# A change to a kernel

A Trainium2 kernel in raw Bass. Each change is traced through the code before it is run; then its result is given, and at the end why.

## The kernel

This version passes the check below. Parts that the changes do not touch are left out, as marked.

~~~python
import concourse.bass as bass
from concourse import mybir
from contextlib import ExitStack
B, D, H, HD = 4, 256, 16, 16
P = 128
G = D // P
TB = 128
CH = 32
NC = TB // CH
N = B * TB
KC = 4
HIST = KC - 1
E, EG, TOPG, TOPK, SCALING = 32, 4, 2, 8, 2.5
# ... lines 14 to 17 left out
TILE = 256
# ... lines 19 to 21 left out
ALU, ACT, AX = mybir.AluOpType, mybir.ActivationFunctionType, mybir.AxisListType
STEP_MAGIC = 1.5 * 2.0 ** 20
TAKEN = -3.0e38
# ... lines 25 to 32 stand in the diff
        self.used, self.place, self.turn = [0] * len(full), {}, {}
    def take(self, name, i, banks):
        turn = self.turn.get(banks, 0)
# ... lines 36 to 63 left out
def stages(j, NB):
    on = {s: j + ahead for s, ahead in (("A", 2), ("B", 1), ("C", 0), ("P", -1)) if 0 <= j + ahead < NB}
    if "P" in on and on["P"] + 1 in (NB * 11 // 16, NB):
        on["H"] = int(on["P"] + 1 == NB)
    return on
def network_kernel(nc, x, wproj, wo, wdelta, wb_state, wgate, wc_state, wshared, wexp, wquant, sel,
                   ident, heads, mean, drow, brow, gbrow, convw, onorm, alog, bdelta, lower, out):
    T = x.shape[1]
    NB = T // TB
    HALVES = 2
    FIRST = NB * 11 // 16
    NR = 3
    CAP = B * FIRST * TB + TILE
    NTH = [B * TB * blocks * TOPK // TILE + E - 1 for blocks in (FIRST, NB - FIRST)]
    NT = sum(NTH)
# ... lines 79 to 86 left out
    with ExitStack() as ctx:
# ... lines 88 to 90 left out
        def sb1(name, shape, dt=F32):
            return first.enter_context(nc.sbuf_tensor(name, shape, dt))
# ... lines 93 to 109 left out
        place = sb("place", [P, NT, 2])
# ... lines 111 to 131 left out
        conv_w = sb1("conv_w", [P, 3, G, KC])
        x_in = sb1("x_in", [P, NC, D])
        sq = sb1("sq", [P, 2 * G, N])
# ... lines 135 to 147 stand in the diff
        u_sb = sb1("u_sb", [P, D])
        s_sb = sb1("s_sb", [P, G, B, 2 * HD])
        xn = sq[:, 0:G, :].rearrange("p g (c d) -> p (g c) d", d=D)
        xT = sq[:, G:2 * G, :]
# ... lines 152 to 157 left out
        eye = sb1("eye", [P, CH])
        caps = sb1("caps", [P, E])
        m_strict = sb1("m_strict", [P, CH])
        m_incl = sb1("m_incl", [P, CH])
# ... lines 162 to 164 left out
        before = sb1("before", [P, P])
        x_res = sb1("x_res", [P, 2, NC, D])
        o = sb1("o", [P, 2, G, NC, B, 2 * HD])
        sq_o = sb1("sq_o", [P, NC * D])
        oT = sb1("oT", [P, G, N])
        h_s = sb1("h_s", [P, SHARED, N])
        o_rs = sb1("o_rs", [P, NC * H])
        xT1 = sb1("xT1", [P, G, N])
        stats, mv, std, off = ({ph: sb1(f"{name}_{ph}", [P, NC] + tail) for ph in ("pre", "route")}
# ... lines 174 to 188 left out
        silu_s = sq_o[:, 0:N]
# ... lines 190 to 192 left out
        SL = (NTH[1] + LAG - 30) // (FIRST - 2)
# ... lines 194 to 236 left out
        s_var, s_ln, s_std, s_off, s_xn = ({ph: sem(f"{name}_{ph}") for ph in PHASES}
# ... lines 238 to 255 left out
        s_ap = sem("s_ap")
        s_apf = sem("s_apf")
        s_tt = sem("s_tt")
        s_r = sem("s_r")
        s_qs = sem("s_qs")
        s_kt = sem("s_kt")
        s_bv = sem("s_bv")
# ... lines 263 to 266 left out
        s_ku = sem("s_ku")
        s_pu = sem("s_pu")
        s_sev = sem("s_sev")
        s_oev = sem("s_oev")
# ... lines 271 to 310 left out
        CHUNKS = NC * NB
# ... lines 312 to 322 left out
        def _(pe):
# ... lines 324 to 333 left out
            banks, tile_banks = (0, 1, 2), TILE_BANKS
# ... lines 335 to 341 left out
            def pairs(i, c, beside=None):
                pe.wait_ge(s_kne, 2 * (i + 1))
                pe.wait_ge(s_nq, i + 1)
                pe.wait_ge(s_apf, NC * i + c)
# ... lines 346 to 355 left out
                last.then_inc(s_ap, 1)
            def from_state(j, c):
                n = NC * j + c
                pe.wait_ge(s_nq, j + 1)
                pe.wait_ge(s_sev, n + 1)
                if n:
                    pe.wait_ge(s_uev, n)
                    pe.wait_ge(s_oev, n)
# ... lines 364 to 373 left out
                last.then_inc(s_qs, 1)
            def solved(j, c, beside=None):
                n = NC * j + c
                pe.wait_ge(s_rev, n + 1)
                pe.wait_ge(s_tt, 2 * j + c // 2 + 1)
# ... lines 379 to 386 left out
            def to_state(j, c):
                n = NC * j + c
                pe.wait_ge(s_uev, n + 1)
                pe.wait_ge(s_kt, j + 1)
# ... lines 391 to 397 left out
                last.then_inc(s_ku, 1)
            def to_output(j, c):
                n = NC * j + c
                pe.wait_ge(s_uev, n + 1)
                pe.wait_ge(s_apf, n + 1)
# ... lines 403 to 407 left out
                last.then_inc(s_pu, 1)
            def input_turn(i, g):
                pe.wait_ge(s_xn["pre"], i + 1)
                turn_rows("XT", i, xn, g)
            def project(i, *ns):
# ... lines 413 to 421 left out
            def norms(i, *ns):
                for n in ns:
                    bank = into(f"NORM{n}", i)
                    pe.wait_ge(s_sq, 4 * i + n + 1)
                    done(pe.matmul(ps[:, bank, :], ones_head[:], sq[:, n, :], start=True, stop=True), bank)
            def attention(p, *ms):
# ... lines 428 to 435 left out
            def route_turn(p, g):
                pe.wait_ge(s_xn["route"], p + 1)
                turn_rows("RT", p, xn_r[:, p % NR, :, 0:D], g)
            def logits(p):
# ... lines 440 to 442 left out
                for c in range(NC):
                    for k in range(G):
                        last = pe.matmul(ps[:, bank, c * E:(c + 1) * E], xT1[:, k, c * P:(c + 1) * P],
                                         w_gate[:, k, :], start=k == 0, stop=k == G - 1)
                done(last, bank)
            def shared_up(p, name, part, n):
# ... lines 449 to 451 left out
                for k in range(G):
                    at = part * G * EI + k * EI
                    last = pe.matmul(ps[:, bank, :], w_shared[:, n, at:at + EI], xT1[:, k, :],
                                     start=k == 0, stop=k == G - 1)
                done(last, bank)
            def shared_down(p):
# ... lines 458 to 468 left out
            def ranks(p):
                pe.wait_ge(s_took, p + 1)
                bank = into("RK", p)
                pe.matmul(ps[:, bank, 0:NC * E], before[:], took[:].rearrange("p c e -> p (c e)"),
                          start=True, stop=False)
                done(pe.matmul(ps[:, bank, 0:NC * E], ones_all[:], macc[:, 0:NC, :].rearrange("p c e -> p (c e)"),
                               start=False, stop=True), bank)
            def tables(h):
# ... lines 477 to 481 left out
                bank = into("TB", h)
                done(pe.transpose(ps[0:8, bank, 0:P], tab_f[:].rearrange("p w q -> p (w q)"), identity[:]), bank)
                pe.wait_ge(s_diag, h + 1)
# ... lines 485 to 578 stand in the diff
                for k in range(G):
                    for r in range(2):
                        last = pe.transpose(ps[:, bank, k * TILE + r * P:k * TILE + (r + 1) * P],
                                            xt[:, t % NX, r, k * P:(k + 1) * P], identity[:])
                done(last, bank)
            def up_tile(t):
                pe.wait_ge(s_wr[t % NW], 16 * (t // NW + 1))
                ring.emptied(pe, "T", t)
                bank = into("GU", t)
# ... lines 588 to 593 left out
            def down_tile(t):
                ring.emptied(pe, "GU", t)
                bank = into("YT", t)
# ... lines 597 to 600 left out
            def slots(n):
                for _ in range(n):
                    t = next(tiles, None)
                    if t is None:
                        return
                    if t < NT:
                        up_tile(t)
                    if t >= LAG:
# ... lines 609 to 624 stand in the diff
            slots(3)
            route_turn(p, 1)
            route_turn(p, 0)
            slots(1)
            shared_up(p, "SG", 0, 0)
            shared_up(p, "SU", 1, 0)
            shared_up(p, "SG", 0, 1)
            logits(p)
            shared_up(p, "SU", 1, 1)
            slots(4)
            ranks(p)
            for _ in shared_down(p):
                pass
            slots(4)
            tables(1)
            tile_banks = ALONE_BANKS
            slots(NTH[0] - EARLY)
            tile_banks = TILE_BANKS
# ... lines 643 to 654 left out
            def inputs(i):
                bank = into("MB", i)
                for b in range(B):
                    for k in range(G):
                        pe.matmul(ps[quad(b), bank, TB:2 * TB], w_bs[:, k, :],
                                  xT3[:, k, :].rearrange("p (c b t) -> p b c t", c=NC, b=B)[:, b],
                                  start=k == 0, stop=k == G - 1)
            def means(i):
# ... lines 663 to 666 left out
                for b in range(B):
# ... lines 668 to 728 left out
            for i in range(NB):
# ... lines 730 to 750 left out
                if i == FIRST - 2:
                    slots(NT)
# ... lines 753 to 756 left out
        def _(sp):
            for dst, src in constants:
                sp.dma_start(dst, src).then_inc(s_const, 16)
            def load_x(i):
                if i:
                    sp.wait_ge(s_xn["pre"], i)
                for src, dst in by_quadrant(x[:, i * TB:(i + 1) * TB, :], x_in):
                    sp.dma_start(dst, src).then_inc(s_x, 16)
            def load_res(i):
                for src, dst in by_quadrant(x[:, i * TB:(i + 1) * TB, :], x_res[:, i % 2]):
                    sp.dma_start(dst, src).then_inc(s_xres[i % 2], 16)
            def store_res(i):
                sp.wait_ge(s_x1, i + 1)
                sp.dma_start(x1s[i], x_res[:, i % 2].rearrange("p c d -> p (c d)")).then_inc(s_x1st, 16)
                sp.wait_ge(s_x1st, 16 * (i + 1))
# ... lines 772 to 777 left out
            sp.wait_ge(s_init, 1)
            for h in range(HALVES):
                for n in range(E):
                    sp.dma_start(xs[h][E * CAP + n * TILE:E * CAP + (n + 1) * TILE, :]
                                 .rearrange("(p r) d -> p (r d)", r=2), zeros[:]).then_inc(s_zero, 16)
            def clear_end(h, e):
                sp.wait_ge(s_ztab, h + 1)
                at = sp.value_load(ztab[0:1, h, e:e + 1], min_val=0, max_val=ROWS - TILE)
                sp.dma_start(xs[h][bass.ds(at, TILE), :].rearrange("(p r) d -> p (r d)", r=2), zeros[:])\
# ... lines 787 to 789 left out
            for j in range(1, NB):
                if j + 3 < NB:
                    load_x(j + 3)
                if j < NB - 1:
                    store_res(j - 1)
                if j == FIRST + 1:
# ... lines 796 to 805 stand in the diff
            def load_tile(t):
                h, n = (0, t) if t < NTH[0] else (1, t - NTH[0])
                at = sp.value_load(tab[n // P:n // P + 1, h, n % P:n % P + 1], min_val=0, max_val=ROWS - TILE)
                if t >= NX:
                    ring.filled(sp, "T", t - NX)
                    sp.wait_ge(s_route, (t - NX) // 2 + 1)
                sp.dma_start(xt[:, t % NX].rearrange("p r d -> p (r d)"),
# ... lines 813 to 815 left out
                e = sp.value_load(tab[q:q + 1, h, n % P:n % P + 1], min_val=0, max_val=E - 1)
                if t >= NW:
                    ring.filled(sp, "YT", t - NW)
                sp.dma_start(wr[:, t % NW, :], wexp[bass.ds(e, 1), :, :].rearrange("o p w -> p (o w)"))\
                    .then_inc(s_wr[t % NW], 16)
            def slots(n):
                for _ in range(n):
                    t = next(tiles, None)
                    if t is None:
                        return
                    if t == NTH[0]:
                        sp.wait_ge(s_ends[1], 16 * E)
                        scattered(sp, SENT * NB)
                    load_tile(t)
                    if t == EARLY:
                        store_res(NB - 2)
                    if t == EARLY + 8:
                        store_res(NB - 1)
                        for dst, src in later:
                            sp.dma_start(dst, src).then_inc(s_later, 16)
                    if t % 4 == 3 and 0 <= t // 4 - EARLY // 2 < E:
                        clear_end(1, t // 4 - EARLY // 2)
            def load_rows(n):
                if n >= CHUNKS:
# ... lines 840 to 842 left out
                if n == NC * FIRST:
                    slots(NT)
                if n in (0, NC * FIRST):
                    for m in range(NY):
                        sp.wait_ge(s_ys[m], 32 * (-(-(sum(NTH[:h + 1]) - m) // NY)))
                if n >= NG:
                    sp.wait_ge(s_comb, n - NG + 1)
# ... lines 850 to 853 left out
                sp.dma_start(yg[:, n % NG, TOPK, :], x1s[i][:, c * D:(c + 1) * D]).then_inc(s_yg[n % NG], 16)
# ... lines 855 to 857 left out
            tiles = iter(range(NT))
# ... lines 859 to 880 left out
            for n in range(2):
                sp.wait_ge(s_store[n], 64 * NB // 2)
        @block.gpsimd
        def _(pool):
# ... lines 885 to 915 left out
        def _(act):
            CONV_ORDER = (2, 3, 0, 1, 4, 5)
            def root(ph, i):
                nc.scalar.preload_act_table_set(LOG_EXP)
                act.wait_ge(s_var[ph], NC * (i + 1))
                nc.scalar.activation(std[ph][:], mv[ph][:, :, 1], ACT.Ln, bias=eps5_col[:]).then_inc(s_ln[ph], 1)
                act.wait_ge(s_ln[ph], i + 1)
                nc.scalar.activation(std[ph][:], std[ph][:], ACT.Exp, scale=-0.5).then_inc(s_std[ph], 1)
# ... lines 924 to 929 left out
            def input_rows(i):
                act.wait_ge(s_prod, i)
                rows("pre", i, xn, x_in)
            def route_rows(p):
                if p >= NR:
                    scattered(act, SENT * (p - NR + 1))
                rows("route", p, xn_r[:, p % NR, :, 0:D], x_res[:, p % 2])
# ... lines 937 to 948 left out
            def key_halves(i):
                act.wait_ge(s_kn, i + 1)
                if i:
                    act.wait_ge(s_ap, NC * i)
                for e in range(2):
                    nc.scalar.activation(kne[:, e], conv[:, G:2 * G, :], ACT.Copy, scale=par[:, e:e + 1])\
                        .then_inc(s_kne, 1)
            def new_rows(j, c):
                n = NC * j + c
                act.wait_ge(s_pu, n + 1)
                if j >= 2:
                    act.wait_ge(s_oT, j - 1)
                nc.scalar.activation(o[:, j % 2, :, c].rearrange("p g b m -> p g (b m)"),
                                     ps[:, QP, 0:D].rearrange("p (g n) -> p g n", g=G), ACT.Copy).then_inc(s_oev, 1)
            def new_values(j, c):
                n = NC * j + c
                act.wait_ge(s_tr, n + 1)
                if n:
                    act.wait_ge(s_pu, n)
                    act.wait_ge(s_ku, n)
                nc.scalar.activation(u_sb[:], ps[:, RU, D:2 * D], ACT.Copy).then_inc(s_uev, 1)
            def history(i):
                nc.scalar.activation(raw[:, :, :, 0:HIST], raw[:, :, :, TB:TB + HIST], ACT.Copy).then_inc(s_hist, 1)
                act.wait_ge(s_hist, i + 1)
            def raws(i, *ns):
                for n in ns:
                    bank = ring.filled(act, f"PROJ{n}", i)
                    if i:
                        act.wait_ge(s_bv, i)
# ... lines 978 to 982 left out
            def betas(i, *gs):
                act.wait_ge(s_prod, i)
                for g in gs:
                    bank = ring.filled(act, f"PROJ{3 * G + g}", i)
                    nc.scalar.activation(beta[:, g, :].rearrange("p (b c t) -> p b c t", b=B, c=NC),
                                         ps[:, bank, :].rearrange("p (c b t) -> p b c t", c=NC, b=B), ACT.Sigmoid)\
                        .then_inc(s_xe[bank], 1)
            def silus(i, *ns):
                for n in ns:
                    act.wait_ge(s_conv, 6 * i + CONV_ORDER.index(n) + 1)
                    nc.scalar.activation(conv[:, n, :], conv[:, n, :], ACT.Silu).then_inc(s_silu, 1)
                    if n < 2 * G:
                        act.wait_ge(s_silu, 6 * i + n + 1)
                        nc.scalar.activation(sq[:, n, :], conv[:, n, :], ACT.Square).then_inc(s_sq, 1)
            def raised(i, *ns):
                for n in ns:
                    bank = ring.filled(act, f"NORM{n}", i)
                    nc.scalar.activation(sq[:, n, :], ps[:, bank, :], ACT.Relu, bias=less_col[:])\
                        .then_inc(s_xe[bank], 1)
            def norm_logs(i):
# ... lines 1003 to 1008 left out
            def norm_roots(i):
                for n in range(2):
                    act.wait_ge(s_nln, 2 * i + n + 1)
                    nc.scalar.activation(sq[:, G * n:G * n + G, :], sq[:, G * n:G * n + G, :], ACT.Exp,
                                         scale=-0.5).then_inc(s_norm, 1)
            def squares(p):
                act.wait_ge(s_oev, NC * (p + 1))
                if p:
                    ring.emptied(act, "SU1", p - 1)
                nc.scalar.activation(sq_o[:], o[:, p % 2].rearrange("p g c b m -> p (g c b m)"), ACT.Square).then_inc(s_osq, 1)
            def inverses(p):
                nc.scalar.preload_act_table_set(LOG_EXP)
                act.wait_ge(s_ored, p + 1)
                nc.scalar.activation(o_rs[:], o_rs[:], ACT.Ln, bias=eps_col[:], scale=1.0 / HD).then_inc(s_oln, 1)
                act.wait_ge(s_oln, p + 1)
                nc.scalar.activation(o_rs[:], o_rs[:], ACT.Exp, scale=-0.5).then_inc(s_orn, 1)
            def halves(name, i, dst, *gs):
                for g in gs or range(G):
                    empty(f"{name}{g}", i, dst[:, g, :])
            def sigmoids(p):
                bank = ring.filled(act, "LG", p)
                nc.scalar.activation(scores[:], ps[:, bank, 0:NC * E].rearrange("p (c e) -> p c e", c=NC),
                                     ACT.Sigmoid).then_inc(s_xe[bank], 1)
            def gate(p, n):
                if n:
# ... lines 1034 to 1113 stand in the diff
                empty("T", t, xT2[:, t % NH].rearrange("p g n -> p (g n)"))
            def tile_gate(t):
                bank = ring.filled(act, "GU", t)
                if t >= NH:
                    ring.emptied(act, "GU", t - NH)
                nc.scalar.activation(sg2[:, t % NH, :], ps[:, bank, 0:TILE], ACT.Silu).then_inc(s_2s, 1)
            def tile_out(t):
# ... lines 1121 to 1123 left out
                bank = ring.filled(act, "YT", t)
# ... lines 1125 to 1128 left out
            def slots(n):
                for _ in range(n):
                    t = next(tiles, None)
                    if t is None:
                        return
                    if t < NT:
                        tile_gate(t)
                    if t >= LAG:
# ... lines 1137 to 1148 stand in the diff
            route_rows(p)
            halves("RT", p, xT1, 1)
            halves("RT", p, xT1, 0)
            slots(1)
# ... lines 1153 to 1159 stand in the diff
                for dst, src in by_quadrant(out[:, i * TB:(i + 1) * TB, :], x3[:, i % NX3]):
                    act.dma_start(dst, src).then_inc(s_store[i % 2], 16)
            def delta_turns(i):
# ... lines 1163 to 1198 left out
            root("tail", 0)
# ... lines 1200 to 1234 left out
        def _(dve):
# ... lines 1236 to 1312 left out
            V.memset(s_sb[:], 0.0).then_inc(s_sev, 1)
# ... lines 1314 to 1353 left out
            def pre_means(i):
                dve.wait_ge(s_x, 64 * (i + 1))
                norm_stats(x_in, "pre", sA)
            def pre_rows(i):
                offsets("pre", i)
# ... lines 1359 to 1373 left out
            def taps(i, *ns):
                for k in range(HIST):
                    for n in ns:
                        tap(i, n, k)
            def query_rows(i):
                dve.wait_ge(s_norm, 2 * (i + 1))
                if i >= 2:
                    dve.wait_ge(s_r, NC * (i - 1))
                sA.did(V.scalar_tensor_tensor(nq[:, i % 2, 1], conv[:, 0:G, :], HD ** -0.5, sq[:, 0:G, :],
                                              ALU.mult, ALU.mult))
            def key_rows(i):
# ... lines 1385 to 1392 left out
            def new_inputs(i):
                dve.wait_ge(s_silu, 6 * (i + 1))
                V.tensor_tensor(conv[:, 2 * G:3 * G, :], conv[:, 2 * G:3 * G, :], beta[:], ALU.mult)\
                    .then_inc(s_prod, 1)
            def key_tokens(i):
                if i >= 2:
                    dve.wait_ge(s_ku, NC * (i - 1))
                V.transpose(kt[:, i % 2].rearrange("p g b c m -> p (g b c m)"),
                            conv[:, G:2 * G, :].rearrange("p g n -> p (g n)")).then_inc(s_kt, 1)
            def value_tokens(i):
                dve.wait_ge(s_prod, i + 1)
                V.transpose(bv[:, i % 2].rearrange("p g b c m -> p (g b c m)"),
                            conv[:, 2 * G:3 * G, :].rearrange("p g n -> p (g n)")).then_inc(s_bv, 1)
            def pair_tiles(i, c):
                dve.wait_ge(s_ap, NC * i + c + 1)
                if i >= 2:
                    dve.wait_ge(s_pu, NC * (i - 2) + c + 1)
# ... lines 1410 to 1415 left out
                V.tensor_tensor(pt[:, i % 2, c], got[:, :, 1, :], m_incl[:].unsqueeze(1).broadcast_to([P, H, CH]),
                                ALU.mult).then_inc(s_apf, 1)
# ... lines 1418 to 1421 left out
            def solve_diagonal():
                sB.wait(dve)
                flat = tu[:].rearrange("p s i k -> p (s i k)").rearrange("p (s r) -> p s r", s=2)
                sT.did(V.memset(flat[:, :, 0:CH * CH:CH + 1], 1.0))
            def solve(j0, j1):
# ... lines 1427 to 1434 left out
            def solve_back(i):
                sT.wait(dve)
                for s in range(2):
                    if i:
                        dve.wait_ge(s_tr, NC * (i - 1) + 2 * (s + 1))
                    V.transpose(tt[:, s].rearrange("p t u -> p (t u)"), tu[:, s].rearrange("p t u -> p (t u)"))\
                        .then_inc(s_tt, 1)
            def right_side(j, c):
                n = NC * j + c
                dve.wait_ge(s_r, n + 1)
                dve.wait_ge(s_bv, j + 1)
# ... lines 1446 to 1448 left out
            def new_state(j, c):
                n = NC * j + c
                dve.wait_ge(s_ku, n + 1)
                dve.wait_ge(s_qs, n + 1)
                V.tensor_tensor(s_sb[:].rearrange("p g b m -> p (g b) m"),
                                ps[:, ST, 0:D].rearrange("p (n m) -> p n m", m=2 * HD),
                                s_mask[:].unsqueeze(1).broadcast_to([P, G * B, 2 * HD]), ALU.mult).then_inc(s_sev, 1)
            def head_sums(p):
                dve.wait_ge(s_osq, p + 1)
                V.tensor_reduce(o_rs[:], sq_o[:].rearrange("p (n d) -> p n d", d=HD), AX.X, ALU.add)\
                    .then_inc(s_ored, 1)
            def head_norm(p):
# ... lines 1461 to 1469 left out
            def residual(p):
# ... lines 1471 to 1478 left out
            def route_rows(p):
                offsets("route", p)
            def choose(p):
# ... lines 1482 to 1539 left out
            def positions(p):
# ... lines 1541 to 1551 left out
            def weights(p):
# ... lines 1553 to 1565 left out
            def gated(p, n):
                ring.emptied(dve, f"SG{n}", p)
                bank = ring.filled(dve, f"SU{n}", p)
                V.tensor_tensor(h_s[:, n, :], silu_s, ps[:, bank, :], ALU.mult).then_inc(s_xe[bank], 1)
            def shared_rows(p, m):
                dve.wait_ge(s_xn["route"], p + 1)
# ... lines 1572 to 1578 left out
            def tables(h):
# ... lines 1580 to 1616 left out
                t0 = sum(NTH[:h])
                st.did(V.tensor_scalar(place[:, t0:t0 + NTH[h], 0], ps[:, bank, 0:NTH[h]], in_tile[:, 0:1], None,
                                       ALU.add))
                V.tensor_scalar(place[:, t0:t0 + NTH[h], 1], ps[:, bank, 0:NTH[h]], in_tile[:, 1:2], None,
# ... lines 1621 to 1713 stand in the diff
                    dve.wait_ge(s_xt[n % NX], 16 * (n // NX + 1))
                    if n >= NRT:
                        dve.wait_ge(s_ys[n % NY], 32 * ((n - NRT) // NY + 1))
# ... lines 1717 to 1730 left out
            def tile_step(t):
                dve.wait_ge(s_2s, t + 1)
                bank = ring.place["GU", t][0]
                if t >= NH:
                    ring.filled(dve, "YT", t - NH)
                V.tensor_tensor(h2[:, t % NH, :], sg2[:, t % NH, :], ps[:, bank, TILE:2 * TILE], ALU.mult)\
                    .then_inc(s_xe[bank], 1)
            def slots(n):
                for _ in range(n):
                    t = next(tiles, None)
                    if t is None:
                        return
                    if t < NT:
# ... lines 1744 to 1754 stand in the diff
            residual(p)
            route_rows(p)
            weights(p - 1)
            slots(4)
            gated(p, 0)
            gated(p, 1)
            choose(p)
            slots(4)
            positions(p)
            weights(p)
            shared_rows(p, 0)
            shared_rows(p, 1)
            slots(4)
            tables(1)
            slots(2)
            sP.did(V.memset(h_last[:], 0.0))
            for p in range(NB):
                if p == NB - 1:
                    dve.wait_ge(s_later, ALL_LATER)
# ... lines 1774 to 1781 stand in the diff
                if c == 0 and i >= NX3:
                    dve.wait_ge(s_store[i % 2], 64 * ((i - NX3) // 2 + 1))
                rows = yg[:, n % NG].rearrange("p k d -> p (k d)")
# ... lines 1785 to 1871 left out
def kernel(**inputs):
# ... lines 1873 to 1877 left out
    def halves(w):
        return np.ascontiguousarray(w.T.reshape(G, P, -1).transpose(1, 0, 2))
# ... lines 1880 to 1927 left out
~~~

## The check

Each version is built for the chip and then run in the instruction-level simulator with its race detector on. The run must end, and the outputs must be finite and agree with the reference within bounds. A version can fail by a data race, a semaphore race, a deadlock, NaN or inf, wrong values, a read of memory that it has not written, or a refusal by the build. The simulator fills memory that was never written with NaN and refuses most reads of bytes that still belong to an earlier tile.

## Change 1, to the kernel above

~~~diff
--- before.py
+++ after.py
@@ -25,8 +25,10 @@
 LOG_EXP = "natural_log_exp_and_others"
 TILE_BANKS = {"T": (3,), "GU": (4, 5, 6), "YT": (7,)}
 ALONE_BANKS = {"T": (3, 0), "GU": (4, 5, 6, 1), "YT": (7, 2)}
+AMID_BANKS = {"T": (4,), "GU": (5,), "YT": (4,)}
 LAG, LEAD = 3, 3
-EARLY = 16
+AMID = 12
+EARLY = 16 + AMID
 class Ring:
     def __init__(self, full, empty):
         self.full, self.empty = full, empty
@@ -135,13 +137,13 @@
         raw = sb1("raw", [P, 3 * G, B, HIST + TB])
         conv = sb1("conv", [P, 3 * G, N])
         beta = sb1("beta", [P, G, N])
+        kne = sb1("kne", [P, 2, G, N])
+        a_c = sb1("a_c", [P, CH, 2 * H])
+        tmp = sb1("tmp", [P, 2 * 240])
         nq = sb1("nq", [P, 2, 2, G, N])
-        kne = sb1("kne", [P, 2, G, N])
         kt = sb1("kt", [P, 2, G, B, NC, 2 * HD])
         bv = sb1("bv", [P, 2, G, B, NC, 2 * HD])
-        a_c = sb1("a_c", [P, CH, 2 * H])
         tu = sb1("tu", [P, 2, CH, CH])
-        tmp = sb1("tmp", [P, 2 * 240])
         tt = sb1("tt", [P, 2, CH, 2 * H])
         pt = sb1("pt", [P, 2, NC, H, CH])
         r_sb = sb1("r_sb", [P, D])
@@ -485,94 +487,6 @@
                 bank = into("BC", h)
                 done(pe.matmul(ps[:, bank, 0:NQ * P], ones_all[:], diag[:].rearrange("p q n -> p (q n)"),
                                start=True, stop=True), bank)
-            for j in range(-2, NB):
-                on = stages(j, NB)
-                a, b_, p = on.get("A"), on.get("B"), on.get("P")
-                A, Bs, C, Ps = a is not None, b_ is not None, "C" in on, p is not None
-                down = shared_down(j - 2) if j >= 2 else iter(())
-                if C:
-                    from_state(j, 0)
-                if Bs:
-                    pairs(b_, 0, down)
-                if C:
-                    solved(j, 0, down)
-                if Bs:
-                    pairs(b_, 1, down)
-                for _ in down:
-                    pass
-                if Ps:
-                    attention(p, 0)
-                    attention(p, 1)
-                if Bs:
-                    pairs(b_, 2)
-                if C:
-                    to_state(j, 0)
-                if A:
-                    input_turn(a, 0)
-                    input_turn(a, 1)
-                if Bs:
-                    pairs(b_, 3)
-                if Ps:
-                    route_turn(p, 1)
-                if A:
-                    project(a, 2)
-                if C:
-                    to_output(j, 0)
-                if A:
-                    project(a, 3)
-                if C:
-                    from_state(j, 1)
-                if A:
-                    project(a, 0)
-                    project(a, 5)
-                if Ps:
-                    route_turn(p, 0)
-                if A:
-                    project(a, 1)
-                if C:
-                    solved(j, 1)
-                if Ps:
-                    shared_up(p, "SG", 0, 0)
-                if C:
-                    to_state(j, 1)
-                if Ps:
-                    shared_up(p, "SU", 1, 0)
-                if C:
-                    to_output(j, 1)
-                if A:
-                    project(a, 7)
-                    project(a, 4)
-                if Ps:
-                    shared_up(p, "SG", 0, 1)
-                if C:
-                    from_state(j, 2)
-                if Ps:
-                    logits(p)
-                    shared_up(p, "SU", 1, 1)
-                if C:
-                    solved(j, 2)
-                if A:
-                    project(a, 6)
-                if C:
-                    to_state(j, 2)
-                    to_output(j, 2)
-                if A:
-                    norms(a, 0)
-                if C:
-                    from_state(j, 3)
-                if A:
-                    norms(a, 1)
-                    norms(a, 3)
-                    norms(a, 2)
-                if C:
-                    solved(j, 3)
-                if Ps:
-                    ranks(p)
-                if C:
-                    to_output(j, 3)
-                    to_state(j, 3)
-                if "H" in on:
-                    tables(on["H"])
             def turn_tile(t):
                 pe.wait_ge(s_xt[t % NX], 16 * (t // NX + 1))
                 bank = into("T", t)
@@ -609,16 +523,145 @@
                         down_tile(t - LAG)
                     if t + LEAD < NT:
                         turn_tile(t + LEAD)
+            for j in range(-2, NB - 1):
+                on = stages(j, NB)
+                a, b_, p = on.get("A"), on.get("B"), on.get("P")
+                A, Bs, C, Ps = a is not None, b_ is not None, "C" in on, p is not None
+                down = shared_down(j - 2) if j >= 2 else iter(())
+                if C:
+                    from_state(j, 0)
+                if Bs:
+                    pairs(b_, 0, down)
+                if C:
+                    solved(j, 0, down)
+                if Bs:
+                    pairs(b_, 1, down)
+                for _ in down:
+                    pass
+                if Ps:
+                    attention(p, 0)
+                    attention(p, 1)
+                if Bs:
+                    pairs(b_, 2)
+                if C:
+                    to_state(j, 0)
+                if A:
+                    input_turn(a, 0)
+                    input_turn(a, 1)
+                if Bs:
+                    pairs(b_, 3)
+                if Ps:
+                    route_turn(p, 1)
+                if A:
+                    project(a, 2)
+                if C:
+                    to_output(j, 0)
+                if A:
+                    project(a, 3)
+                if C:
+                    from_state(j, 1)
+                if A:
+                    project(a, 0)
+                    project(a, 5)
+                if Ps:
+                    route_turn(p, 0)
+                if A:
+                    project(a, 1)
+                if C:
+                    solved(j, 1)
+                if Ps:
+                    shared_up(p, "SG", 0, 0)
+                if C:
+                    to_state(j, 1)
+                if Ps:
+                    shared_up(p, "SU", 1, 0)
+                if C:
+                    to_output(j, 1)
+                if A:
+                    project(a, 7)
+                    project(a, 4)
+                if Ps:
+                    shared_up(p, "SG", 0, 1)
+                if C:
+                    from_state(j, 2)
+                if Ps:
+                    logits(p)
+                    shared_up(p, "SU", 1, 1)
+                if C:
+                    solved(j, 2)
+                if A:
+                    project(a, 6)
+                if C:
+                    to_state(j, 2)
+                    to_output(j, 2)
+                if A:
+                    norms(a, 0)
+                if C:
+                    from_state(j, 3)
+                if A:
+                    norms(a, 1)
+                    norms(a, 3)
+                    norms(a, 2)
+                if C:
+                    solved(j, 3)
+                if Ps:
+                    ranks(p)
+                if C:
+                    to_output(j, 3)
+                    to_state(j, 3)
+                if "H" in on:
+                    tables(on["H"])
+            j, p = NB - 1, NB - 2
+            tiles = iter(range(NT + LAG))
+            tile_banks = AMID_BANKS
+            down = shared_down(p - 1)
+            from_state(j, 0)
+            solved(j, 0, down)
+            for _ in down:
+                pass
+            pe.wait_ge(s_apf, CHUNKS)
+            for t in range(LEAD):
+                turn_tile(t)
+            attention(p, 0)
+            attention(p, 1)
+            slots(1)
+            to_state(j, 0)
+            slots(2)
+            route_turn(p, 1)
+            to_output(j, 0)
+            from_state(j, 1)
+            route_turn(p, 0)
+            slots(1)
+            solved(j, 1)
+            shared_up(p, "SG", 0, 0)
+            to_state(j, 1)
+            shared_up(p, "SU", 1, 0)
+            slots(1)
+            to_output(j, 1)
+            shared_up(p, "SG", 0, 1)
+            from_state(j, 2)
+            logits(p)
+            shared_up(p, "SU", 1, 1)
+            slots(1)
+            solved(j, 2)
+            to_state(j, 2)
+            to_output(j, 2)
+            slots(2)
+            from_state(j, 3)
+            slots(1)
+            solved(j, 3)
+            to_output(j, 3)
+            to_state(j, 3)
+            slots(1)
+            ranks(p)
+            slots(2)
+            tile_banks = TILE_BANKS
             p = NB - 1
             pe.wait_ge(s_sev, CHUNKS + 1)
-            pe.wait_ge(s_apf, CHUNKS)
             pe.wait_ge(s_uev, CHUNKS)
             pe.wait_ge(s_oev, CHUNKS)
-            tiles = iter(range(NT + LAG))
             for _ in shared_down(p - 1):
                 pass
-            for t in range(LEAD):
-                turn_tile(t)
             slots(2)
             attention(p, 0)
             attention(p, 1)
@@ -796,10 +839,11 @@
                     for e in range(E):
                         clear_end(0, e)
             sp.wait_ge(s_tab, 1)
-            sp.wait_ge(s_ku, CHUNKS)
-            sp.wait_ge(s_pu, CHUNKS)
-            sp.wait_ge(s_oev, CHUNKS)
-            sp.wait_ge(s_sev, CHUNKS + 1)
+            sp.wait_ge(s_ap, CHUNKS)
+            sp.wait_ge(s_kt, NB)
+            sp.wait_ge(s_bv, NB)
+            sp.wait_ge(s_tt, 2 * NB)
+            sp.wait_ge(s_qs, CHUNKS - NC)
             sp.wait_ge(s_zero, 16 * HALVES * E)
             sp.wait_ge(s_ends[0], 16 * E)
             scattered(sp, SENT * FIRST)
@@ -1034,80 +1078,6 @@
                     ring.emptied(act, f"SU{n - 1}", p)
                 empty(f"SG{n}", p, silu_s, ACT.Silu)
             act.wait_ge(s_ready, 1)
-            for j in range(-2, NB):
-                on = stages(j, NB)
-                a, b_, p = on.get("A"), on.get("B"), on.get("P")
-                A, Bs, C, Ps = a is not None, b_ is not None, "C" in on, p is not None
-                if Bs:
-                    key_halves(b_)
-                if Ps:
-                    squares(p)
-                    inverses(p)
-                if A:
-                    root("pre", a)
-                if C:
-                    new_values(j, 0)
-                if A:
-                    input_rows(a)
-                if Ps:
-                    root("route", p)
-                if A:
-                    halves("XT", a, xT, 1)
-                    halves("XT", a, xT, 0)
-                if Ps:
-                    route_rows(p)
-                if C:
-                    new_rows(j, 0)
-                if Ps:
-                    halves("RT", p, xT1, 1)
-                if A:
-                    history(a)
-                    raws(a, 3)
-                    raws(a, 2)
-                    raws(a, 0)
-                if Ps:
-                    halves("RT", p, xT1, 0)
-                if A:
-                    raws(a, 5)
-                    raws(a, 1)
-                if C:
-                    new_values(j, 1)
-                if Ps:
-                    gate(p, 0)
-                if A:
-                    betas(a, 1)
-                if C:
-                    new_rows(j, 1)
-                if A:
-                    silus(a, 0)
-                    raws(a, 4)
-                if Ps:
-                    gate(p, 1)
-                    sigmoids(p)
-                if A:
-                    silus(a, 1)
-                if C:
-                    new_values(j, 2)
-                if A:
-                    betas(a, 0)
-                if C:
-                    new_rows(j, 2)
-                if A:
-                    silus(a, 2)
-                    silus(a, 3)
-                    raised(a, 0)
-                    raised(a, 1)
-                    silus(a, 4)
-                    raised(a, 3)
-                    raised(a, 2)
-                    norm_logs(a)
-                if C:
-                    new_values(j, 3)
-                if A:
-                    norm_roots(a)
-                    silus(a, 5)
-                if C:
-                    new_rows(j, 3)
             def tile_in(t):
                 if t >= NH:
                     ring.filled(act, "GU", t - NH)
@@ -1137,12 +1107,112 @@
                         tile_out(t - LAG)
                     if t + LEAD < NT:
                         tile_in(t + LEAD)
+            for j in range(-2, NB - 1):
+                on = stages(j, NB)
+                a, b_, p = on.get("A"), on.get("B"), on.get("P")
+                A, Bs, C, Ps = a is not None, b_ is not None, "C" in on, p is not None
+                if Bs:
+                    key_halves(b_)
+                if Ps:
+                    squares(p)
+                    inverses(p)
+                if A:
+                    root("pre", a)
+                if C:
+                    new_values(j, 0)
+                if A:
+                    input_rows(a)
+                if Ps:
+                    root("route", p)
+                if A:
+                    halves("XT", a, xT, 1)
+                    halves("XT", a, xT, 0)
+                if Ps:
+                    route_rows(p)
+                if C:
+                    new_rows(j, 0)
+                if Ps:
+                    halves("RT", p, xT1, 1)
+                if A:
+                    history(a)
+                    raws(a, 3)
+                    raws(a, 2)
+                    raws(a, 0)
+                if Ps:
+                    halves("RT", p, xT1, 0)
+                if A:
+                    raws(a, 5)
+                    raws(a, 1)
+                if C:
+                    new_values(j, 1)
+                if Ps:
+                    gate(p, 0)
+                if A:
+                    betas(a, 1)
+                if C:
+                    new_rows(j, 1)
+                if A:
+                    silus(a, 0)
+                    raws(a, 4)
+                if Ps:
+                    gate(p, 1)
+                    sigmoids(p)
+                if A:
+                    silus(a, 1)
+                if C:
+                    new_values(j, 2)
+                if A:
+                    betas(a, 0)
+                if C:
+                    new_rows(j, 2)
+                if A:
+                    silus(a, 2)
+                    silus(a, 3)
+                    raised(a, 0)
+                    raised(a, 1)
+                    silus(a, 4)
+                    raised(a, 3)
+                    raised(a, 2)
+                    norm_logs(a)
+                if C:
+                    new_values(j, 3)
+                if A:
+                    norm_roots(a)
+                    silus(a, 5)
+                if C:
+                    new_rows(j, 3)
+            j, p = NB - 1, NB - 2
+            tiles = iter(range(NT + LAG))
+            squares(p)
+            inverses(p)
+            new_values(j, 0)
+            for t in range(LEAD):
+                tile_in(t)
+            slots(1)
+            root("route", p)
+            slots(1)
+            route_rows(p)
+            slots(1)
+            new_rows(j, 0)
+            halves("RT", p, xT1, 1)
+            halves("RT", p, xT1, 0)
+            slots(1)
+            new_values(j, 1)
+            gate(p, 0)
+            slots(1)
+            new_rows(j, 1)
+            gate(p, 1)
+            sigmoids(p)
+            slots(1)
+            new_values(j, 2)
+            new_rows(j, 2)
+            slots(3)
+            new_values(j, 3)
+            new_rows(j, 3)
+            slots(3)
             p = NB - 1
             squares(p)
             inverses(p)
-            tiles = iter(range(NT + LAG))
-            for t in range(LEAD):
-                tile_in(t)
             slots(2)
             root("route", p)
             slots(3)
@@ -1153,7 +1223,7 @@
             gate(p, 0)
             gate(p, 1)
             sigmoids(p)
-            slots(NTH[0] - 6)
+            slots(NTH[0] - AMID - 6)
             def store(i):
                 ring.emptied(act, "QO0", i)
                 ring.emptied(act, "QO1", i)
@@ -1621,93 +1691,6 @@
                                 ALU.add).then_inc(s_xe[bank], 1)
                 st.wait(dve)
                 ring.emptied(dve, "BC", h)
-            for j in range(-2, NB):
-                on = stages(j, NB)
-                a, b_, p = on.get("A"), on.get("B"), on.get("P")
-                A, Bs, C, Ps = a is not None, b_ is not None, "C" in on, p is not None
-                if C:
-                    right_side(j, 0)
-                if Ps:
-                    head_sums(p)
-                if Bs:
-                    pair_tiles(b_, 0)
-                if Ps:
-                    head_norm(p)
-                if A:
-                    pre_means(a)
-                if Bs:
-                    key_tokens(b_)
-                if j >= 2:
-                    shared_rows(j - 2, 0)
-                if Bs:
-                    pair_tiles(b_, 1)
-                if j >= 2:
-                    shared_rows(j - 2, 1)
-                if A:
-                    pre_rows(a)
-                if Bs:
-                    value_tokens(b_)
-                if Ps:
-                    residual(p)
-                if Bs:
-                    pair_tiles(b_, 2)
-                if C:
-                    new_state(j, 0)
-                if Ps:
-                    route_rows(p)
-                    if p:
-                        weights(p - 1)
-                if Bs:
-                    pair_tiles(b_, 3)
-                    solve_diagonal()
-                    solve(1, 7)
-                    solve(7, 11)
-                if C:
-                    right_side(j, 1)
-                if Bs:
-                    solve(11, 14)
-                if A:
-                    taps(a, 2, 3)
-                if Bs:
-                    solve(14, 16)
-                if C:
-                    new_state(j, 1)
-                if Bs:
-                    solve(16, 19)
-                if Ps:
-                    gated(p, 0)
-                if A:
-                    taps(a, 0, 1)
-                if Bs:
-                    solve(19, 22)
-                if C:
-                    right_side(j, 2)
-                if Bs:
-                    solve(22, 26)
-                if Ps:
-                    gated(p, 1)
-                if A:
-                    taps(a, 4, 5)
-                if C:
-                    new_state(j, 2)
-                if Ps:
-                    choose(p)
-                if C:
-                    right_side(j, 3)
-                if Bs:
-                    solve(26, 31)
-                    solve_back(b_)
-                if Ps:
-                    positions(p)
-                if A:
-                    query_rows(a)
-                if C:
-                    new_state(j, 3)
-                if A:
-                    key_rows(a)
-                    new_inputs(a)
-                if "H" in on:
-                    tables(on["H"])
             def route_tiles(t):
                 st = sR
                 for n in (t, t + 1):
@@ -1744,11 +1727,128 @@
                         tile_step(t)
                     if t % 2 == 0 and t + 2 < NT:
                         route_tiles(t + 2)
-            p = NB - 1
+            for j in range(-2, NB - 1):
+                on = stages(j, NB)
+                a, b_, p = on.get("A"), on.get("B"), on.get("P")
+                A, Bs, C, Ps = a is not None, b_ is not None, "C" in on, p is not None
+                if C:
+                    right_side(j, 0)
+                if Ps:
+                    head_sums(p)
+                if Bs:
+                    pair_tiles(b_, 0)
+                if Ps:
+                    head_norm(p)
+                if A:
+                    pre_means(a)
+                if Bs:
+                    key_tokens(b_)
+                if j >= 2:
+                    shared_rows(j - 2, 0)
+                if Bs:
+                    pair_tiles(b_, 1)
+                if j >= 2:
+                    shared_rows(j - 2, 1)
+                if A:
+                    pre_rows(a)
+                if Bs:
+                    value_tokens(b_)
+                if Ps:
+                    residual(p)
+                if Bs:
+                    pair_tiles(b_, 2)
+                if C:
+                    new_state(j, 0)
+                if Ps:
+                    route_rows(p)
+                    if p:
+                        weights(p - 1)
+                if Bs:
+                    pair_tiles(b_, 3)
+                    solve_diagonal()
+                    solve(1, 7)
+                    solve(7, 11)
+                if C:
+                    right_side(j, 1)
+                if Bs:
+                    solve(11, 14)
+                if A:
+                    taps(a, 2, 3)
+                if Bs:
+                    solve(14, 16)
+                if C:
+                    new_state(j, 1)
+                if Bs:
+                    solve(16, 19)
+                if Ps:
+                    gated(p, 0)
+                if A:
+                    taps(a, 0, 1)
+                if Bs:
+                    solve(19, 22)
+                if C:
+                    right_side(j, 2)
+                if Bs:
+                    solve(22, 26)
+                if Ps:
+                    gated(p, 1)
+                if A:
+                    taps(a, 4, 5)
+                if C:
+                    new_state(j, 2)
+                if Ps:
+                    choose(p)
+                if C:
+                    right_side(j, 3)
+                if Bs:
+                    solve(26, 31)
+                    solve_back(b_)
+                if Ps:
+                    positions(p)
+                if A:
+                    query_rows(a)
+                if C:
+                    new_state(j, 3)
+                if A:
+                    key_rows(a)
+                    new_inputs(a)
+                if "H" in on:
+                    tables(on["H"])
+            j, p = NB - 1, NB - 2
             tiles = iter(range(NT + LAG))
+            right_side(j, 0)
+            head_sums(p)
+            head_norm(p)
             shared_rows(p - 1, 0)
             shared_rows(p - 1, 1)
+            residual(p)
             route_tiles(0)
+            slots(1)
+            new_state(j, 0)
+            route_rows(p)
+            slots(1)
+            weights(p - 1)
+            slots(1)
+            right_side(j, 1)
+            slots(1)
+            new_state(j, 1)
+            gated(p, 0)
+            slots(1)
+            right_side(j, 2)
+            gated(p, 1)
+            slots(1)
+            new_state(j, 2)
+            slots(2)
+            right_side(j, 3)
+            slots(1)
+            choose(p)
+            new_state(j, 3)
+            slots(1)
+            positions(p)
+            slots(2)
+            p = NB - 1
+            shared_rows(p - 1, 0)
+            shared_rows(p - 1, 1)
             head_sums(p)
             head_norm(p)
             slots(2)
@@ -1774,8 +1874,8 @@
                     V.tensor_tensor(d_diag[:], d_diag[:], identity[:].unsqueeze(1).broadcast_to([P, G, P]), ALU.mult)\
                         .then_inc(s_skip, 1)
                     quantize(qa0, qb0, qc0, G * D // QB, sQ, slots).then_inc(s_wqr, 1)
-                slots((NTH[0] - EARLY) // NB)
-            slots((NTH[0] - EARLY) % NB - 6)
+                slots((NTH[0] - EARLY - 6) // NB)
+            slots((NTH[0] - EARLY - 6) % NB)
             def combine(i, c):
                 n = NC * i + c
                 dve.wait_ge(s_yg[n % NG], 32 * (n // NG + 1))
~~~

### Trace

1. Hunks in order.
- Constants: `AMID_BANKS` (T and YT in bank 4, GU in bank 5), `AMID = 12`, `EARLY` 16 to 28.
- SBUF: `kne`, `a_c`, `tmp` move in front of `nq`; no size changes.
- PE: the block loop stops at `NB - 1`. The last trip is written out with 12 tile slots, and the `s_apf` wait comes earlier.
- SP: four waits (`s_ku`, `s_pu`, `s_oev`, `s_sev`) become `s_ap`, `s_kt`, `s_bv`, `s_tt`, `s_qs >= CHUNKS - NC`.
- ACT: same split, `slots(NTH[0] - AMID - 6)`.
- DVE: same split, and the `- 6` moves inside the division.

2. Slot counts before the old tail.
- PE: 1+2+1+1+1+1+2+1+1+... needs care. As listed it is 1, 2, 1, 1, 1, 2, 1, 1, 2 = 12.
- ACT: 1,1,1,1,1,1,3,3 = 12.
- DVE: 1,1,1,1,1,1,2,1,1,2 = 12.
- PE tail: 2+3+1+4+4 = 14, then `NTH[0] - 28`, which with the 12 makes NTH[0]-2 by the printed calls. Before it was 14 + NTH[0]-16, the same point.
- ACT keeps its total, since AMID is subtracted once.
- DVE tail: 2+4+4+4+2 = 16, giving 28, then NTH[0]-34 in all, ending at NTH[0]-6. The old sum was 16 + NTH[0]-22, also NTH[0]-6.

The three engines agree.

3. Does the shifted `clear_end(1, t // 4 - EARLY // 2)` still clear all 32 ends before SP waits `s_ends[1]` at 16*E? `EARLY // 2` is 14, so the trips are t = 59, 63, ..., 183. NTH[0] = 16*FIRST + 31. The passing version needed t = 159 < NTH[0], so FIRST >= 9. The new one needs FIRST >= 10. T is not printed; NB = 16 gives FIRST = 11 and NTH[0] = 207, which holds. Only FIRST = 9 (NB = 14) would break it.

At t = 59 SP waits `s_ztab` 2. DVE `tables(1)` comes after 26 slots and needs loads only a few tiles ahead, so there is no cycle.

4. SBUF reuse: which first-phase bytes are dead when `load_tile(0)` starts?
- `pairs` reads `kne` and `nq`; `s_ap >= CHUNKS` closes both.
- `conv` is read by ACT `key_halves` (PE waits `s_kne` before `s_ap`), by `key_tokens` (`s_kt`) and by `value_tokens` (`s_bv`).
- `raw`, `sq` and `x_in` have their last uses ahead of `new_inputs(NB-1)`, and `beta` has its last in it; all are reached through `s_prod` and `s_bv`.
- - `a_c` and `tmp` have their last uses before `solve_back`; `s_tt >= 2 * NB` covers them.
- `from_state` also reads `nq`. `s_qs >= CHUNKS - NC` covers blocks up to NB-2, which is slot 0 for even NB, while slot 1 stays live.

With the move, `x_in` through slot 0 of `nq` is one run: 4096 + 8192 + 12576 + 12288 + 4096 + 8192 + 4096 + 1920 + 8192 = 63648 bytes. Are the early tile buffers inside it? Their allocation lines are left out. The reorder puts exactly the dead buffers below the live half of `nq`. The live `kt`, `bv`, `tt`, `pt`, `u_sb` and `s_sb` lie above. Nothing printed contradicts this.

5. Other writers of tile buffers: ACT `tile_in` follows a PE turn, which waits `s_xt`. DVE `route_tiles` waits `s_xt`. `tile_step` follows `s_2s`. All hang on the SP loads. `h_last` is cleared after slot 28.

6. PSUM. Tiles use banks 4 and 5 while `RU`, `QP` and `ST` remain live. `wait_ge(s_apf, CHUNKS)` before the first turn says DVE has read every pair product. The bank numbers of the pairs are left out. `banks` takes 0 to 2, leaving five: three fixed names and 1024 floats of pair output (two banks). Banks 4 and 5 as the pair banks fit. Before banks 3, 6 and 7 are used, PE waits `s_sev`, `s_uev` and `s_oev` at their final values. The Trainium skill's PSUM page warns that any two engines on one bank and quadrant collide; these waits and the ring's answer that for the visible uses.

7. T and YT in one bank: slot t does up(t), down(t-3), turn(t+3). Down(t-3) needs T(t+2) emptied, which is ACT `tile_in(t+2)` in its slot t-1. Turn(t+3) needs `tile_out(t-3)`, ACT's second act in slot t, ahead of `tile_in(t+3)`. Turns 0, 1, 2 alternate with `tile_in(0..2)`. GU in one bank makes up(t) need `tile_step(t-1)`.

8. Cross-engine order, first trips. PE turns 0 to 2 precede attention. ACT reaches `tile_in` after `squares`, `inverses` (needs DVE `head_sums`) and `new_values(j,0)` (needs `solved(j,0)`); all come earlier. DVE `residual` needs attention, issued before PE slot 0. DVE slot 0 frees GU 0 for PE slot 1. `new_state(j,0)` needs `to_state(j,0)`, after PE slot 0: fine. ACT `root("route")` follows residual, and `route_rows` needs DVE offsets between DVE slots 0 and 1. ACT slot 1 does not need them.

9. Middle. PE `from_state(j,1)` needs `new_rows(j,0)`, after ACT slot 2, which needs PE slot 2, already issued. `solved(j,1)` needs DVE `right_side(j,1)`, after DVE slot 2. `logits` reuses the bank of SG0, emptied by `gate(p,0)` before ACT slot 4. SU1 reuses SU0's, emptied by `gated(p,0)` before DVE slot 4. ACT `sigmoids` needs logits, issued before PE slot 5. DVE `gated(p,1)` needs SU1, also before slot 5.

10. Last trips. `right_side(j,3)` comes after DVE slot 7 and needs `from_state(j,3)` after PE slot 7, which needs only DVE slot 6. `solved(j,3)` needs it back, before DVE slot 8. `new_values(j,3)` follows ACT slot 8, which needs PE slot 8, before `solved(j,3)`. `choose` feeds `ranks`, after PE slot 9, and PE slot 9 needs DVE slot 8. `positions` needs `ranks`, before PE slot 10. No cycle is found.

11. Pool is left out and unchanged in the diff. If it sends block NB-2's rows before tile outputs, those wait until `weights(NB-2)` after 14 DVE slots. Before, 2+4+4 = 10 preceded `positions(NB-1)` and `weights(NB-1)`. `positions(NB-1)` now comes after 22. Whether Pool places that send by `EARLY` is not shown. A fixed place that comes too early, with few `NY` buffers, would hang at the `s_ys` waits. This stays open.

12. `store_res(NB-2)` at t = 28 waits `s_x1` NB-1, reached after 12 DVE slots. `residual(NB-1)` writes the other half of `x_res`. `store_res(NB-1)` at t = 36 needs `shared_rows(NB-1, 1)`, after 22 slots. Whether SP's run-ahead matters is settled by DVE not needing tile 36 by then.

13. Weighing: the waits, banks and counts match across engines. The riskiest new access is that of the tile buffers over `nq` slot 0 and its lower neighbours while block NB-1 still reads slot 1. It is closed by `sp.wait_ge(s_qs, CHUNKS - NC)` with `s_ap` and `s_tt`. Remaining doubts are Pool's hidden order (a hang) and the buffers' extent (a race). A pass is forecast.

Verdict before the run: it passes the check (chance of passing: 68 in 100).

### Result

The version passed the check. It also gave the right result on a Trainium2 chip.

## Why change 1 passed

A near version deadlocked:

~~~text
DeadlockException: Deadlock detected!
simulate(): machine quiescent with 15 timeline(s) still parked — deadlock:
  Core 0: ACT waits for DVE, DVE waits for ACT.
  Core 0: ACT is stuck at I-49598 (Activation, kernel.py:965): s_var_tail (Sem123) is 0 and must be >= 4. DVE I-59400 (BNStatsAggregate, kernel.py:1314) would add 1, but comes 22 instructions after I-59364, where DVE is stuck; 63 more instructions would add to it.
  Core 0: DVE is stuck at I-59364 (EventSemaphore, just before kernel.py:1719): s_2s (Sem208) is 228 and must be >= 229. ACT I-49603 (Activation, kernel.py:1089) would add 1, but comes 4 instructions after I-49598, where ACT is stuck; 89 more instructions would add to it.
[cut]
~~~

From that version to this one:

~~~diff
--- before.py
+++ after.py
@@ -1875,6 +1875,6 @@
                         .then_inc(s_skip, 1)
                     quantize(qa0, qb0, qc0, G * D // QB, sQ, slots).then_inc(s_wqr, 1)
-                slots((NTH[0] - EARLY) // NB)
-            slots((NTH[0] - EARLY) % NB - 6)
+                slots((NTH[0] - EARLY - 6) // NB)
+            slots((NTH[0] - EARLY - 6) % NB)
             def combine(i, c):
                 n = NC * i + c
~~~

The easiest place to break is the DVE slot count before the tail. `EARLY` becomes 28, and the printed `slots` calls of DVE must still sum to `NTH[0] - 6` ahead of `combine`, as in the kernel before the change. `quantize` is also handed `slots`, and its body is left out, so any slots it runs come on top in every version. The printed slots give 12 + 16 = 28. Then `slots((NTH[0] - EARLY - 6) // NB)` in each of NB trips, plus `slots((NTH[0] - EARLY - 6) % NB)`, add exactly `NTH[0] - 34`.

The near version took the 6 from the remainder: `slots((NTH[0] - EARLY) % NB - 6)`. `range` of a negative count runs nothing, so a remainder below 6 loses part of the subtraction. T is not printed, but the message gives NB: `s_2s` ends at 228 + 1 + 89 = 318, which is NT = 16 * NB + 62 for NB = 16, and `s_var_tail` ends at 1 + 63 = 64 = NC * NB. So `NTH[0]` is 207: 179 = 11 * 16 + 3, and the printed calls of DVE come to 28 + 176 = 204 slots, three more than 201. The older kernel had 191 = 11 * 16 + 15, and 15 - 6 = 9 was safe.

The message fits: DVE waits at I-59364 for `s_2s` 229, that is `tile_step(228)`, while ACT has gated 228 tiles and waits at I-49598 for `s_var_tail`, which DVE adds 22 instructions later. The excess of three follows from NB = 16. The stop is at tile 228 and not near 204, because both engines run further slots in lines left out before the tail statistics. The rule comes from the code and the message: a slot run ahead of the tail statistics may not need a gate that ACT issues after them.

The trace in hindsight. The forecast was right. Step 2 decided it: 12 slots on each engine, then DVE "ending at NTH[0]-6", recounted as 28 + NTH[0] - 34. It never asked why the 6 moved inside the division, so the clamp of a negative remainder went unseen. It also took NTH[0]-6 as the whole DVE count, though `quantize` receives `slots` and may run more; only the sum of the printed calls is shown to be unchanged.

One false start in step 2: "2+1+1+1+1+2", where PE has three single slots between the twos; the same step corrects it, and 12 stands. Of the other numbers, 63648 bytes and t = 59 to 183 hold.

Steps 4 and 6 rest on left-out allocation and bank lines, step 9 on an unseen bank order, step 3 on a guessed NB, which the near version's message bears out as 16. The pass settles Pool's order in step 11 and SP's run-ahead in step 12 for this run's size, and shows no race from the buffers' extent.

To carry over. When a constant feeding a quotient-and-remainder split of loop trips changes, recompute each count with real numbers, and check that no remainder minus a constant goes negative, since `range` then silently drops the subtraction and one engine runs ahead of its partner.
